# A change to a kernel

A Trainium2 kernel in raw Bass. Each change is traced through the code before it is run; then its result is given, and at the end why.

## The inputs

From the reference program:

~~~python
kernel_name = 'mk_decoder_preln_d2_seqx_r4_c74ec9'
~~~

The reference program's inputs, by name, type and shape:

~~~text
x: float32 [32, 112, 256]
ctx_768: float32 [32, 375, 192]
L0_attn_W_qk: float32 [256, 1024]
L0_attn_b_qk: float32 [1024]
L0_attn_W_v: float32 [256, 512]
L0_attn_b_v: float32 [512]
L0_attn_W_out: float32 [512, 256]
L0_attn_b_out: float32 [256]
L0_attn_ln_gamma: float32 [256]
L0_attn_ln_beta: float32 [256]
L0_xattn_Wq: float32 [256, 256]
L0_xattn_bq: float32 [256]
L0_xattn_Wk: float32 [256, 192]
L0_xattn_bk: float32 [256]
L0_xattn_Wv: float32 [256, 192]
L0_xattn_bv: float32 [256]
L0_xattn_Wo: float32 [256, 256]
L0_xattn_bo: float32 [256]
L0_ffn_gate_w: float32 [256, 8]
L0_ffn_gate_b: float32 [8]
L0_ffn_w1: float32 [8, 256, 1024]
L0_ffn_b1: float32 [8, 1024]
L0_ffn_w2: float32 [8, 1024, 256]
L0_ffn_b2: float32 [8, 256]
L1_attn_ln_g: float32 [256]
L1_attn_ln_b: float32 [256]
L1_attn_W_in: float32 [256, 1152]
L1_attn_b_in: float32 [1152]
L1_attn_W_out: float32 [512, 256]
L1_attn_b_out: float32 [256]
L1_attn_gamma_q: float32 [128]
L1_attn_beta_q: float32 [128]
L1_attn_gamma_k: float32 [128]
L1_attn_beta_k: float32 [128]
L1_xattn_norm_g: float32 [256]
L1_xattn_norm_b: float32 [256]
L1_xattn_tnorm_g: float32 [192]
L1_xattn_tnorm_b: float32 [192]
L1_xattn_Wq: float32 [256, 256]
L1_xattn_bq: float32 [256]
L1_xattn_Wk: float32 [192, 256]
L1_xattn_bk: float32 [256]
L1_xattn_Wv: float32 [192, 256]
L1_xattn_bv: float32 [256]
L1_ffn_router_w: float32 [8, 256]
L1_ffn_w1: float32 [8, 256, 512]
L1_ffn_w2: float32 [8, 512, 256]
~~~

## The kernel

This version passes the check below. Parts that the changes do not touch are left out, as marked.

~~~python
from contextlib import ExitStack
import numpy as np
import concourse.bass as bass
from concourse import mybir
ALU = mybir.AluOpType
ACT = mybir.ActivationFunctionType
F32 = mybir.dt.float32
AX_X = mybir.AxisListType.X
P = 128
EPS = 1e-5
GROUP = 4
ONE = 1
TWO = 2
LAST_STAGE = 7
def wide(ap, axis, n):
    shape = list(ap.shape)
    shape[axis] = n
    return ap.broadcast_to(shape)
class Parts:
    pass
class Chain:
    def __init__(self, eng, sem, before=0, length=None):
        self.eng, self.sem, self.before, self.length, self.n = eng, sem, before, length, 0
# ... lines 24 to 27 left out
    def close(self):
        assert self.length == self.n, (self.length, self.n)
def decoder(nc, d, out):
    B, T, D = d["x"].shape
    NG = B // GROUP
    GT = GROUP * T
    KD = D // P
    NKV = d["ctx_768"].shape[1]
    DC = d["ctx_768"].shape[2]
    KB = 125
    NJ = NKV // KB
    C1 = DC - P
    XH, XD = 16, D // 16
    XU = 4
    SU = XH // XU
    HALF = P // 2
    AH, AD = 8, 64
    E = 8
    SLOTS = 2 * P
    HALVES = (2 * B * T - E) // P + E
    PAIRED = HALVES // 2
    NT = PAIRED + E // 2
    ctx = ExitStack()
    with ctx:
        def sb(name, shape, dt=F32):
            return ctx.enter_context(nc.sbuf_tensor(name, shape, dt))
        stage_sems = []
        def sem(name):
            stage_sems.append(nc.alloc_semaphore(name=name))
            return stage_sems[-1]
        counts = []
        def count(name, start=ONE):
            counts.append((sem(name), start))
            return counts[-1][0]
# ... lines 62 to 70 left out
        psum = ctx.enter_context(nc.psum_tensor("banks", [P, 8, 512], F32))
        bank = [psum[:, i, :] for i in range(8)]
# ... lines 73 to 108 left out
        early = ctx.enter_context(ExitStack())
        def first_stage(name, shape):
            return early.enter_context(nc.sbuf_tensor(name, shape, F32))
# ... lines 112 to 121 left out
        XP = 4
        x_loaded = [sem(f"x_loaded{i}") for i in range(XP)]
# ... lines 124 to 184 left out
        with nc.Block() as block:
            @block.sync
            def _(sp):
                per = B // XP
                for i in range(XP):
                    sp.dma_start(x[:, i * per:(i + 1) * per, :],
                                 d["x"][i * per:(i + 1) * per].rearrange("b t d -> t b d")).then_inc(x_loaded[i], 16)
                for dst, src in setup_loads:
                    sp.dma_start(dst, src, allow_slow_non_contiguous=True).then_inc(loads, 16)
                for dst, src in later_loads:
                    sp.dma_start(dst, src, allow_slow_non_contiguous=True).then_inc(later, 16)
            @block.gpsimd
            def _(pool):
                made = Chain(pool, const_ready)
                made(pool.memset(ident[:], 0.0))
                made(pool.affine_select(out=ident[:], in_=ident[:], compare_op=ALU.not_equal, fill=1.0,
                                        base=0, pattern=[[-1, P]], channel_multiplier=1))
                for n in range(2):
                    wt = xa[n]
                    made(pool.memset(wt.wk[C1:P, 1, :], 0.0))
                    made(pool.memset(wt.wv[C1:P, 1, :], 0.0))
            @block.vector
            def _(dve):
                for b in range(B):
                    if b % (B // XP) == 0:
                        dve.wait_ge(x_loaded[b // (B // XP)], 16)
                    residual_stats(dve, b)
                dve.wait_ge(fold_ps, 1)
                dve.tensor_tensor(w.bo[:], w.bo[:], bank[0][0:T, 0:D], ALU.add)
                dve.tensor_tensor(xa[0].post[:], xa[0].post[:], bank[3][0:T, 0:D], ALU.add)
            @block.tensor
            def _(pe):
                pe.wait_ge(loads, 16 * len(setup_loads))
                for k in range(4):
                    pe.matmul(bank[0][0:T, 0:D], wide(w.bv[:, k:k + 1], 1, T), w.o[:, k, :],
                              start=(k == 0), stop=(k == 3))
                for k in range(KD):
                    last = pe.matmul(bank[3][0:T, 0:D], wide(xa[0].bv[:, k:k + 1], 1, T), xa[0].wo[:, k, :],
                                     start=(k == 0), stop=(k == KD - 1))
                last.then_inc(fold_ps, 1)
# ... lines 225 to 277 left out
        def rows_by_head(act, by_head, ps, rows_ready):
            for n in range(2):
                turned = ps[0:1, n * D:(n + 1) * D].rearrange("o (p h d) -> o h d p", h=2, d=XD)
# ... lines 281 to 309 left out
        def make_rstd_dve(dve, chain, std_ready, std_asked, stats, rs, tmp, double, six=None, width=D):
# ... lines 311 to 314 left out
            dve.sem_inc(std_asked, 1)
# ... lines 316 to 324 left out
        env = Parts()
        env.nc, env.d, env.B, env.T, env.D, env.NG, env.GT, env.KD = (
            nc, d, B, T, D, NG, GT, KD)
        env.NKV, env.DC, env.KB, env.NJ, env.C1, env.XH, env.XD, env.AH = (
            NKV, DC, KB, NJ, C1, XH, XD, AH)
        env.AD, env.E, env.bank, env.x, env.mv, env.rstd, env.ident, env.norm_tmp = (
            AD, E, bank, x, mv, rstd, ident, norm_tmp)
        env.stat6, env.scratch, env.w, env.xa, env.sem, env.count, env.start_counts = (
            stat6, scratch, w, xa, sem, count, start_counts)
        env.psum, env.XU, env.SU, env.HALF = psum, XU, SU, HALF
        env.residual_stats, env.make_rstd_dve, env.make_rstd_act = (
            residual_stats, make_rstd_dve, make_rstd_act)
# ... lines 337 to 351 stand in the diff
        for stage in stages[:LAST_STAGE]:
            stage(env)
# ... lines 354 to 365 stand in the diff
    UNITS = GROUP * 2
    HU = H // 2
    SCORE = (bank[0], bank[1])
    TURNED, PV, OT, Y = bank[2], bank[3], bank[6], bank[7]
# ... lines 370 to 375 left out
    with ExitStack() as st:
        def sb(name, shape):
            return st.enter_context(nc.sbuf_tensor(name, shape, F32))
# ... lines 379 to 383 left out
        xn = sb("sa_xn", [T, GROUP, D])
# ... lines 385 to 395 left out
        count, flag = e.count, sem
        std_asked, std_ready = flag("sa_std_asked"), flag("sa_std_ready")
        pre = flag("sa_pre")
        xn_ready = count("sa_xn_ready")
        xT_ps = count("sa_xT_ps")
        xT_ready = count("sa_xT_ready")
# ... lines 402 to 425 left out
        with nc.Block() as block:
            @block.sync
            def _(sp):
                for b in range(B):
                    sp.wait_ge(c_read, ONE + least(b - CROWS + 1))
                    rows_of = e.d["ctx_768"][b].rearrange("(j p) c -> p j c", p=e.KB)
                    for at in (slice(0, R16), slice(R16, e.KB)):
                        sp.dma_start(crows[at, b % CROWS], rows_of[at]).then_inc(c_loaded[b % CROWS], 16)
            @block.tensor
            def _(pe):
                def job(g, r, j, n):
                    to = JOB[n % 2]
                    if j == "xT":
                        pe.wait_ge(xn_ready, ONE + g * GROUP + GROUP)
# ... lines 440 to 444 left out
                    if j in ("q", "k"):
                        wt, done, ready, to = (w.q, q_ps, q_ready, JOB[0]) if j == "q" else \
                                              (w.k, k_ps, k_ready, JOB[1])
                        if n == 0:
                            pe.wait_ge(xT_ready, ONE + g * KD + KD)
# ... lines 450 to 667 left out
        HALF = 2.0 ** -0.5
# ... lines 669 to 674 left out
            def _(pool):
                e.fold_wide(pool, wide_ready)
            @block.tensor
            def _(pe):
                e.fold_pe(pe, wide_ready)
                e.bias_rows(pe, 0, bank[2], rows_ps)
                pe.wait_ge(rows_ready, 4)
                e.bias_cols(pe, rows, bank[3], cols_ps)
# ... lines 683 to 724 left out
def context_writer(e, layer, first, n, tag, sb):
    nc, sem, bank, ident, d = e.nc, e.sem, e.bank, e.ident, e.d
    H, HD, KB, NJ, NKV, DC, C1, VH = e.XH, e.XD, e.KB, e.NJ, e.NKV, e.DC, e.C1, e.VH
    D = e.D
# ... lines 729 to 737 left out
    halves = sb(tag + "halves", [P, 2, 2, 2, NKV + 1], F32R)
# ... lines 739 to 772 left out
    def sync(sp):
        sp.wait_ge(preset, PRESETS)
        for i in range(min(n, LOADS)):
            load(sp, i)
        done = LOADS
        for i in range(n):
            if layer == 1:
                while done < min(n, i + 2 + LOADS):
                    load(sp, done)
                    done += 1
            store(sp, i)
            if layer == 0 and i + LOADS < n:
                load(sp, i + LOADS)
    def stored(sp):
        for r in range(2):
            sp.wait_ge(k_stored[r], 16 * ((n + 1 - r) // 2))
            sp.wait_ge(v_stored[r], 16 * ((n + 1 - r) // 2))
# ... lines 790 to 797 left out
    def project(pe, i):
# ... lines 799 to 808 left out
        for js, to, done, ready in ((range(2), V01[i % 2], v01_ps, v01_ready),
                                    (range(2, NJ), V2[i % 2], v2_ps, v2_ready)):
            pe.wait_ge(ready, ONE + least(i - 1))
            for j in js:
                at = j % 2 * D
# ... lines 814 to 817 left out
    def tensor(pe, i):
        if layer == 1:
            if i == 0:
                turn(pe, 0)
            if i + 1 < n:
                turn(pe, i + 1)
        project(pe, i)
    def all_read(pe):
        pe.wait_ge(k_low, ONE + 2 * n)
        pe.wait_ge(v01_ready, ONE + n)
        pe.wait_ge(v2_ready, ONE + n)
# ... lines 829 to 852 left out
    def presets(dve):
        dve.memset(v[:], 0.0).then_inc(preset, 1)
        dve.wait_ge(preset, 1)
        dve.memset(v[:, :, :, :, HD:VH], 1.0).then_inc(preset, 1)
        for r in range(2):
            dve.tensor_scalar(halves[:, r, :, :, NKV], ident[:, 0:4].rearrange("p (m l) -> p m l", l=2),
                              0.0, None, ALU.mult).then_inc(preset, 1)
        if layer == 0:
            dve.memset(ctxT[C1:P, :, 1, :], 0.0).then_inc(preset, 1)
        else:
            dve.memset(cnat[:, :, :, DC:CW], 0.0).then_inc(preset, 1)
    def norm(dve, i):
        r = i % LOADS
        dve.wait_ge(ctx_loaded[r], 32 * (i // LOADS) + 32)
        for j in range(NJ):
            row = (first + i) * NJ + j
# ... lines 869 to 887 left out
    c.sync, c.stored, c.tensor, c.all_read = sync, stored, tensor, all_read
    c.scalar, c.presets, c.vector = scalar, presets, vector
    return c
def project_context(e):
    nc, sem, bank = e.nc, e.sem, e.bank
    B = e.B
    with ExitStack() as st:
        def sb(name, shape, dt=F32):
            return st.enter_context(nc.sbuf_tensor(name, shape, dt))
# ... lines 897 to 905 left out
            def _(sp):
                c.sync(sp)
                c.stored(sp)
            @block.tensor
            def _(pe):
                for i in range(B):
                    c.tensor(pe, i)
                    if i == HEADS:
                        pe.wait_ge(fold_chain, e.FOLDS)
                        e.bias_rows(pe, 1, bank[0], rows_ps)
                    if i == COLS:
                        pe.wait_ge(rows_ready, 4)
                        e.bias_cols(pe, rows, bank[1], cols_ps)
            @block.scalar
            def _(act):
                for i in range(B):
                    c.scalar(act, i)
                    if i == ASK:
                        e.make_rstd_act(act, c_std, c_asked, ctmp)
                    if i == HEADS:
                        act.wait_ge(fold_chain, e.FOLDS)
                        e.weights_by_head(act, 1)
                        act.wait_ge(rows_ps, 1)
                        e.rows_by_head(act, rows, bank[0], rows_ready)
                    if i == COLS:
                        act.wait_ge(cols_ps, 1)
                        e.bias_by_head(act, 1, bank[1])
            @block.vector
            def _(dve):
                c.presets(dve)
                for i in range(B):
                    c.vector(dve, i)
                    if i == ASK:
                        chain = Chain(dve, c_chain)
                        e.make_rstd_dve(dve, chain, c_std, c_asked, e.cmv, e.crstd[:], ctmp, False, e.cstat, e.DC)
                        e.fold_dve(dve, fold_chain)
def cross_attention(e, layer):
    nc, sem, psum, bank, x, mv, rstd, ident, d = e.nc, e.sem, e.psum, e.bank, e.x, e.mv, e.rstd, e.ident, e.d
    T, D, B, NG, KD, H, HD = e.T, e.D, e.B, e.NG, e.KD, e.XH, e.XD
    KB, NJ, NKV = e.KB, e.NJ, e.NKV
    HU, SU, HALF = e.XU, e.SU, e.HALF
# ... lines 947 to 951 left out
    SS = SU * NJ
    VW, VH = P // HU, e.VH
# ... lines 954 to 957 left out
    RING = 4
# ... lines 959 to 961 left out
    with ExitStack() as st:
        def sb(name, shape, dt=F32):
            return st.enter_context(nc.sbuf_tensor(n_ + name, shape, dt))
        def count(name):
            return e.count(n_ + name)
        def flag(name):
            return sem(n_ + name)
        xn = sb("xn", [T, D])
# ... lines 970 to 985 left out
        zeroed, made = flag("zeroed"), flag("made")
# ... lines 987 to 989 left out
        xn_ready, xT_ps, xT_ready = count("xn_ready"), count("xT_ps"), count("xT_ready")
# ... lines 991 to 1004 left out
        with nc.Block() as block:
            @block.sync
            def _(sp):
                def load_keys(g, s, half):
# ... lines 1009 to 1013 left out
                    for h in range(2):
                        for again in range(2):
                            at = h * HALF + again * 2 * HD
# ... lines 1017 to 1030 left out
                def load_query(g, s):
# ... lines 1032 to 1034 left out
                    for h in range(2):
                        for l in range(2):
                            for again in range(2):
                                at = h * HALF + (2 * l + again) * HD
# ... lines 1039 to 1060 left out
            def _(pe):
# ... lines 1062 to 1111 left out
                def values(g, u):
# ... lines 1113 to 1117 left out
                    for c in range(NJ):
                        for j in range(HU):
                            at = (c * H + q * HU + j) * VH
# ... lines 1121 to 1145 left out
                def group(g, is_first, last):
                    for i in range(NU * NJ):
                        u, c = divmod(i, NJ)
                        s, at = divmod(i, SS)
# ... lines 1150 to 1180 left out
            def _(act):
                e.make_rstd_act(act, std_ready, std_asked, e.norm_tmp)
                def copy_xT(g, s):
# ... lines 1184 to 1186 left out
                    act.activation(xnT[:].rearrange("p k t -> p (k t)"), JOB[:, 0:KD * T],
                                   ACT.Copy).then_inc(xT_ready, 1)
# ... lines 1189 to 1204 left out
                def group(g, is_first, last):
                    for i in range(NU * NJ):
                        u, c = divmod(i, NJ)
                        s, at = divmod(i, SS)
# ... lines 1209 to 1225 left out
            def _(pool):
                def make_diag(g, u):
                    pool.wait_ge(max_done, ONE + g * (2 * NU) + 2 * (u + 1))
                    pool.wait_ge(st_ps, ONE + since(g, NU * NJ, NJ * (u - RING + 1)))
                    pool.tensor_tensor(diag[:, u % RING], wide(ident[0:T, 0:T].unsqueeze(1), 1, HU),
                                      wide(mx[:, u % RING, :].unsqueeze(2), 2, T), ALU.mult).then_inc(diag_ready, 1)
                def add_post(g, s):
                    b = g * GROUP + s
                    pool.wait_ge(xn_ready, ONE + b + 1)
# ... lines 1235 to 1256 left out
            def _(dve):
                dve.memset(v[:, :, VROW:], 0.0).then_inc(made, 1)
                chain = Chain(dve, pre)
                e.make_rstd_dve(dve, chain, std_ready, std_asked, mv, rstd[:], e.norm_tmp, layer == 1, e.stat6)
                dve.tensor_scalar(ones[:], ident[0:T, 0:KB], 0.0, 1.0, ALU.mult, ALU.add).then_inc(made, 1)
                def norm_x(g, s):
                    b = g * GROUP + s
                    dve.wait_ge(xT_ps, ONE + b)
                    dve.tensor_scalar(xn[:], x[:, b, :], mv[:, b, 0:1], rstd[:, bass.ds(b, 1)],
                                      ALU.subtract, ALU.mult).then_inc(xn_ready, 1)
                def split_q(g, s):
# ... lines 1268 to 1270 left out
                    dve.tensor_tensor(q_all[:], JOB[:, 0:KD * T].rearrange("p (m t) -> p m t", t=T),
                                      wide(a.bq[:].unsqueeze(2), 2, T), ALU.add).then_inc(q_ready, 1)
# ... lines 1273 to 1305 left out
                def group(g, is_first, last):
                    for i in range(NU * NJ):
                        u, c = divmod(i, NJ)
                        s, at = divmod(i, SS)
# ... lines 1310 to 1333 left out
def experts(e, layer):
    nc, sem, bank, x, mv, rstd, ident, d = e.nc, e.sem, e.bank, e.x, e.mv, e.rstd, e.ident, e.d
    T, D, B, NG, GT, KD, E = e.T, e.D, e.B, e.NG, e.GT, e.KD, e.E
    n_ = f"f{layer}_"
    w1_d, w2_d = d[f"L{layer}_ffn_w1"], d[f"L{layer}_ffn_w2"]
    FF = w1_d.shape[2]
    NF = FF // P
    BIG = 3.0e38
    SLOTS = e.SLOTS
# ... lines 1343 to 1349 stand in the diff
        def count(name, start=ONE):
# ... lines 1351 to 1358 stand in the diff
        xn_ready, xT_ps, xT_ready = count("xn_ready"), count("xT_ps"), count("xT_ready")
# ... lines 1360 to 1369 stand in the diff
            logit = tmp("logit", [T, B, E])
            iota_i = tmp("iota_i", [T, NI], mybir.dt.int32)
            iota = tmp("iota", [T, NI])
            before = tmp("before", [T, T])
            ones = tmp("ones", [T, T])
            t0, one1, one2 = tmp("t0", [T, B, E]), tmp("one1", [T, B, E]), tmp("one2", [T, B, E])
            both = tmp("both", [T, B, E])
            num = tmp("num", [T, B, E])
            run = tmp("run", [T, 2, B, E])
            top = tmp("top", [T, 6, B])
            steps = tmp("steps", [T, E, STEPS])
            tiles = tmp("tiles", [T, 2, E])
            tend = tmp("tend", [T, 2, 2, E])
            jump = tmp("jump", [T, E])
# ... lines 1384 to 1390 stand in the diff
            with nc.Block() as block:
                @block.sync
                def _(sp):
                    gate = d["L0_ffn_gate_w"] if layer == 0 else d["router_T"]
                    with nc.allow_non_contiguous_dma(reason="eight columns of the gate"):
# ... lines 1396 to 1411 stand in the diff
                    made(pool.iota(iota_i[:], pattern=[[1, NI]], base=0, channel_multiplier=0))
                    made(pool.memset(ones[:], 1.0))
# ... lines 1414 to 1421 stand in the diff
                    def turn_in(g):
                        pe.wait_ge(xn_ready, ONE + g * GROUP + GROUP)
                        if g >= 2:
                            pe.wait_ge(xT_ready, ONE + (g - 1) * KD)
# ... lines 1426 to 1430 left out
                    def gate(g):
                        pe.wait_ge(xT_ready, ONE + (g + 1) * KD)
# ... lines 1433 to 1441 left out
                    for g in range(NG):
                        if g + 1 < NG:
                            turn_in(g + 1)
                        gate(g)
                    pe.wait_ge(chosen, 1)
                    pe.wait_ge(const_made, 4)
# ... lines 1448 to 1453 stand in the diff
                    for g in range(NG):
                        for k in range(KD):
                            act.wait_ge(xT_ps, ONE + g * KD + k + 1)
                            if g >= 2:
                                act.wait_ge(logit_ps, ONE + g - 1)
                            act.activation(xTg[:, g % 2, k, :], bank[g % 2 * KD + k][:, 0:GT], ACT.Copy)\
                               .then_inc(xT_ready, 1)
                    act.wait_ge(exp_asked, 1)
                    act.activation(top[:, 2, :], top[:, 2, :], ACT.Exp).then_inc(exp_done, 1)
                @block.vector
                def _(dve):
# ... lines 1465 to 1467 left out
                    def normed(g):
                        for s in range(GROUP):
                            b = g * GROUP + s
                            dve.tensor_scalar(xn[:, b, :], x[:, b, :], mv[:, b, 0:1], rstd[:, b:b + 1],
                                              ALU.subtract, ALU.mult).then_inc(xn_ready, 1)
# ... lines 1473 to 1481 left out
                    normed(0)
                    normed(1)
                    for g in range(NG):
                        if g + 2 < NG:
# ... lines 1486 to 1494 stand in the diff
                    def first_of_max(values, value, index, onehot):
                        link(dve.tensor_reduce(top[:, value, :], values, AX_X, ALU.max))
                        link(dve.tensor_tensor(t0[:], values, over_experts(value), ALU.is_equal))
                        link(dve.tensor_scalar(t0[:], t0[:], -float(E), float(E), ALU.mult, ALU.add))
                        link(dve.tensor_tensor(t0[:], t0[:], iw, ALU.add))
                        link(dve.tensor_reduce(top[:, index, :], t0[:], AX_X, ALU.min))
                        link(dve.tensor_tensor(onehot[:], iw, over_experts(index), ALU.is_equal))
# ... lines 1502 to 1506 left out
                    dve.sem_inc(chosen, 1)
                    link(dve.tensor_tensor(top[:, 2, :], top[:, 3, :], top[:, 0, :], ALU.subtract))
                    dve.sem_inc(exp_asked, 1)
# ... lines 1510 to 1516 left out
                    at, step = 0, 1
                    while step < B:
# ... lines 1519 to 1521 left out
                        at, step = 1 - at, 2 * step
# ... lines 1523 to 1556 left out
                    link(dve.tensor_tensor(num[:], run[:, at], num[:], ALU.subtract))
                    nf = num[:].rearrange("t b n -> t (b n)")
                    link(dve.tensor_tensor(nf, nf, bank[6][0:T, 0:B * E], ALU.add))
                    link(dve.tensor_tensor(far[:], num[:], wide(pairs.unsqueeze(1), 1, B), ALU.is_ge))
                    link(dve.tensor_tensor(far[:], far[:], wide(jump[:].unsqueeze(1), 1, B), ALU.mult))
                    link(dve.tensor_tensor(num[:], num[:], wide(single.unsqueeze(1), 1, B), ALU.add))
                    link(dve.tensor_tensor(num[:], num[:], far[:], ALU.add))
# ... lines 1564 to 1570 stand in the diff
        x_slots = tile_sb("x_slots", [P, 2, NS, D])
        xT = tile_sb("xT", [P, 2, KD, SLOTS])
        w1 = tile_sb("w1", [P, 2, KD, FF])
        w2 = tile_sb("w2", [P, 2, NF, D])
        b1 = tile_sb("b1", [P, 2, NF])
# ... lines 1576 to 1594 stand in the diff
                for r in range(2):
                    tile(i * 2 + r, i, r)
            for n in range((PAIRED - 1) // 2 * 2, NT):
# ... lines 1598 to 1625 stand in the diff
                    sp.wait_ge(y_ready, TWO + n - 1)
                    expert = sp.value_load(owner[0:1, bass.ds(n, 1)], min_val=0, max_val=E - 1)
                    one = bass.ds(expert, 1)
                    sp.dma_start(w1[:, r], w1_d[one].rearrange("o (k p) f -> p (o k) f", p=P))\
                      .then_inc(w_loaded[r], 16)
                    sp.dma_start(w2[:, r], w2_d[one].rearrange("o (k p) n -> p (o k) n", p=P))\
                      .then_inc(w_loaded[r], 16)
                    if layer == 0:
# ... lines 1634 to 1661 stand in the diff
                            at = (k * NS + j) * P
                            last = pe.transpose(bank[0][:, at:at + P], x_slots[:, r, j, k * P:(k + 1) * P],
                                                ident[:])
                    last.then_inc(turned, 1)
                def tile(n, i, r):
                    width = halves(n) * P
# ... lines 1668 to 1675 left out
                    if after(n, i, r):
                        turn(*after(n, i, r))
                    pe.wait_ge(y_ready, TWO + n - 1)
                    for j in range(halves(n)):
                        for f in range(NF):
                            if j == 0:
                                pe.wait_ge(h_raw if layer == 0 else h_ready, ONE + n * NF + f + 1)
# ... lines 1683 to 1692 stand in the diff
            def _(act):
                def copy_xT(n, i, r):
                    act.wait_ge(turned, TWO + n + 1)
                    width = halves(n) * P
                    act.activation(xT[:, r, :, 0:width],
                                   bank[0][:, 0:KD * SLOTS].rearrange("p (k s) -> p k s", s=SLOTS)[:, :, 0:width],
                                   ACT.Copy).then_inc(xT_copied, 1)
                def tile(n, i, r):
                    width = halves(n) * P
                    for f in range(NF):
                        act.wait_ge(up_ps, ONE + n * NF + f + 1)
                        act.wait_ge(down_ps, ONE + n)
                        if layer == 0:
                            act.activation(hT[:, f, 0:width], bank[1 + f % 3][:, 0:width], ACT.Gelu,
                                           bias=b1[:, r, f:f + 1]).then_inc(h_raw, 1)
                        else:
# ... lines 1709 to 1717 stand in the diff
            def _(dve):
                def tile(n, i, r):
                    width = halves(n) * P
                    if layer == 1:
                        for f in range(NF):
# ... lines 1723 to 1726 left out
                    dve.wait_ge(y_free, TWO + n - 1)
                    for j in range(halves(n)):
                        ps = bank[4 + 2 * r + j][:, 0:D]
                        if layer == 0:
                            last = dve.tensor_tensor(y[:, r, j, :], ps, b2[:, r, :], ALU.add)
# ... lines 1732 to 1750 stand in the diff
                @block.sync
                def _(sp):
                    late.sync(sp)
# ... lines 1754 to 1793 stand in the diff
    EE = 512
    NE = EE // P
    with ExitStack() as st:
        def sb(name, shape):
            return st.enter_context(nc.sbuf_tensor("ga_" + name, shape, F32))
        def count(name):
            return e.count("ga_" + name)
        def flag(name):
            return sem("ga_" + name)
        rstd1 = sb("rstd1", [T, B])
        xn = sb("xn", [T, GROUP, D])
# ... lines 1805 to 1813 left out
        xn_ready, xT_ps, xT_ready = count("xn_ready"), count("xT_ps"), count("xT_ready")
# ... lines 1815 to 1824 left out
        with nc.Block() as block:
            @block.tensor
            def _(pe):
                def turn_in(g):
                    pe.wait_ge(xn_ready, ONE + g * GROUP + GROUP)
# ... lines 1830 to 1840 left out
                def base(g):
                    pe.wait_ge(xT_ready, ONE + g * KD + KD)
# ... lines 1843 to 1855 left out
                def scores(g):
                    pe.wait_ge(qk_ready, ONE + g * 2 + 2)
                    for s in range(GROUP):
                        at = slice(s * T, (s + 1) * T)
                        last = pe.matmul(bank[3][0:T, at], kT[:, at], qT[:, at], start=True, stop=True)
                    last.then_inc(a_ps, 1)
                def attend(g):
                    pe.wait_ge(a_ready, ONE + g + 1)
                    pe.wait_ge(v_ready, ONE + g * GROUP + GROUP)
                    for m in range(NE):
                        if m >= 2:
                            pe.wait_ge(u_ready, ONE + g * NE + m + 1)
                        for s in range(GROUP):
                            at = slice(s * T, (s + 1) * T)
# ... lines 1870 to 1913 left out
            def _(act):
                e.make_rstd_act(act, std1, asked1, e.norm_tmp)
                e.make_rstd_act(act, std2, asked2, e.norm_tmp)
                def copy_xT(g):
                    for k in range(KD):
# ... lines 1919 to 1921 left out
                        act.activation(xnT[:, g % 2, k, :], bank[k][:, 0:GT], ACT.Copy).then_inc(xT_ready, 1)
                def silu_z(g):
                    act.wait_ge(z_ps, ONE + g + 1)
                    act.wait_ge(qk_ready, ONE + g * 2)
                    act.activation(zT[:], bank[2][:, 0:GT], ACT.Silu, bias=w.b_in_u[:, 8:9]).then_inc(z_ready, 1)
# ... lines 1927 to 1934 left out
                def relu(g):
                    act.wait_ge(a_ps, ONE + g + 1)
                    act.wait_ge(av_ps, ONE + g * NE)
                    act.activation(aT[:], bank[3][0:T, 0:GT], ACT.Relu, scale=1.0 / T).then_inc(a_relu, 1)
# ... lines 1939 to 1958 left out
            def _(pool):
                for g in range(NG):
                    pool.wait_ge(xn1_ready, ONE + g * GROUP + GROUP)
                    pool.tensor_tensor(xn1[:], xn1[:], wide(w.b_out[:].unsqueeze(1), 1, GROUP), ALU.add)\
                        .then_inc(xn1_based, 1)
# ... lines 1964 to 2055 left out
~~~

## The check

Each version is built for the chip and then run in the instruction-level simulator with its race detector on. The run must end, and the outputs must be finite and agree with the reference within bounds. A version can fail by a data race, a semaphore race, a deadlock, NaN or inf, wrong values, a read of memory that it has not written, or a refusal by the build. The simulator fills memory that was never written with NaN and refuses most reads of bytes that still belong to an earlier tile. The race detector takes semaphore waits and drains, with what follows from them, as order. Queue order serves between TensorE's matmuls and transposes, except in the row-tile case below; on another engine it does not order a compute instruction's write after an earlier compute instruction's read, whatever the distance. It also counts as data races, when nothing orders them, two engines on one PSUM bank and 32-partition quadrant, reads included; two matmuls from different row tiles of one tiling mode into one bank and quadrant; and two Pool instructions in which different Q7 cores both read or both write the same 16 partitions, the cores being counted from each operand's start partition. A wait on an engine's compute instruction covers its earlier compute instructions. Most reads of SBUF or PSUM bytes last written under another tensor's name are refused, padding included.

## Change 1, to the kernel above

~~~diff
--- before.py
+++ after.py
@@ -337,15 +337,16 @@
         env.k_halves = nc.dram_tensor("k_halves", [B, 2, 2, P, NKV + 1], F32, kind="Internal").ap()
         env.v_rows = nc.dram_tensor("v_rows", [B, P, NJ * XH * (XD + 1)], F32, kind="Internal").ap()
         env.q_halves = nc.dram_tensor("q_halves", [2, 2, 2, P, T], F32, kind="Internal").ap()
-        slot_x = nc.dram_tensor("slot_x", [(NT + PAIRED) * P, D], F32, kind="Internal").ap()
-        slot_y = nc.dram_tensor("slot_y", [(NT + PAIRED) * P, D], F32, kind="Internal").ap()
+        env.x_rows = nc.dram_tensor("x_rows", [ONE + B * T, D], F32, kind="Internal").ap()
+        env.y_rows = nc.dram_tensor("y_rows", [ONE + 2 * B * T + (NT + PAIRED) * P, D], F32, kind="Internal").ap()
+        env.out = out
         env.cstat = cstat
         env.cmv, env.crstd, env.VH = cmv, crstd, XD + 1
         env.fold_wide, env.fold_pe, env.fold_dve, env.FOLDS = fold_wide, fold_pe, fold_dve, FOLDS
         env.bias_rows, env.rows_by_head, env.bias_cols = bias_rows, rows_by_head, bias_cols
         env.bias_by_head, env.weights_by_head = bias_by_head, weights_by_head
         env.later, env.later_n = later, 16 * len(later_loads)
-        env.slot_x, env.slot_y, env.SLOTS, env.NT, env.PAIRED = slot_x, slot_y, SLOTS, NT, PAIRED
+        env.SLOTS, env.NT, env.PAIRED = SLOTS, NT, PAIRED
         end_stage()
         stages = [self_attention, project_context, lambda e: cross_attention(e, 0), lambda e: experts(e, 0),
                   gated_attention, lambda e: cross_attention(e, 1), lambda e: experts(e, 1)]
@@ -354,12 +355,6 @@
             end_stage()
             if stage is self_attention:
                 early.close()
-        stored = sem("out_stored")
-        with nc.Block() as block:
-            @block.sync
-            def _(sp):
-                sp.dma_start(out.rearrange("b t d -> t b d"), x[:]).then_inc(stored, 16)
-                sp.wait_ge(stored, 16)
 def self_attention(e):
     nc, sem, bank, x, mv, rstd, ident, w = e.nc, e.sem, e.bank, e.x, e.mv, e.rstd, e.ident, e.w
     T, D, B, NG, GT, KD, H, HD = e.T, e.D, e.B, e.NG, e.GT, e.KD, e.AH, e.AD
@@ -1343,7 +1338,10 @@
     NS = SLOTS // P
     NT, PAIRED = e.NT, e.PAIRED
     STEPS = -(-B * T // SLOTS)
-    NI = max(NT, STEPS, E)
+    NQ = NS * PAIRED + NT - PAIRED
+    NI = max(NT, STEPS, E, P)
+    ROUND = 2.0 ** 23
+    PARTS = 4
     with ExitStack() as st:
         def sb(name, shape, dt=F32):
             return st.enter_context(nc.sbuf_tensor(n_ + name, shape, dt))
@@ -1351,8 +1349,8 @@
             return e.count(n_ + name, start)
         def flag(name):
             return sem(n_ + name)
-        xn = sb("xn", [T, B, D])
-        where = sb("where", [T, 2, B], mybir.dt.uint32)
+        came = sb("came", [P, NQ], mybir.dt.uint32)
+        goes = sb("goes", [P, NQ], mybir.dt.uint32)
         share = sb("share", [T, 2, B])
         owner = sb("owner", [1, NT], mybir.dt.int32)
         gate_loads, std_asked, std_ready, pre = flag("gate_loads"), flag("std_asked"), flag("std_ready"), flag("pre")
@@ -1360,10 +1358,11 @@
         logit_ps, logit_read = count("logit_ps"), count("logit_read")
         const_made, exp_asked, exp_done = flag("const_made"), flag("exp_asked"), flag("exp_done")
         top_chain, chosen, rank_ps = flag("top_chain"), flag("chosen"), flag("rank_ps")
-        cleared = flag("cleared")
+        rows_out, spread, slots_ps = flag("rows_out"), flag("spread"), flag("slots_ps")
         with ExitStack() as inner:
             def tmp(name, shape, dt=F32):
                 return inner.enter_context(nc.sbuf_tensor(n_ + name, shape, dt))
+            xn = tmp("xn", [T, B, D])
             xTg = tmp("xTg", [P, 2, KD, GT])
             gw = tmp("gate_w", [P, KD, E])
             gb = tmp("gate_b", [T, E])
@@ -1384,7 +1383,13 @@
             far = tmp("far", [T, B, E])
             own = tmp("own", [1, 2, NT, E])
             own1 = tmp("own1", [1, 3, NT])
-            zero = tmp("zero", [P, 7 * D]) if layer == 0 else None
+            zero = tmp("zero", [1, D])
+            row_i = tmp("row_i", [T, 2, B], mybir.dt.int32)
+            row = tmp("row", [T, 2 * B])
+            column, line = tmp("column", [T, 2 * B]), tmp("line", [T, 2 * B])
+            is_column, is_line = tmp("is_column", [T, 2 * B, NQ]), tmp("is_line", [T, 2 * B, P])
+            lower = tmp("lower", [P, NQ])
+            spare_i, spare = tmp("spare_i", [P, NQ], mybir.dt.int32), tmp("spare", [P, NQ])
             with_bias = layer == 0
             gate_dmas = 2 if with_bias else 1
             e.start_counts()
@@ -1396,16 +1401,13 @@
                         sp.dma_start(gw[:], gate.rearrange("(k p) n -> p k n", p=P)).then_inc(gate_loads, 16)
                     if with_bias:
                         sp.dma_start(gb[:], d["L0_ffn_gate_b"].partition_broadcast(T)).then_inc(gate_loads, 16)
-                    if layer == 0:
-                        sp.wait_ge(const_made, 5)
-                        rows_ = e.slot_x.rearrange("(p r) c -> p (r c)", p=P)
-                        width = (NT + PAIRED) * D
-                        n = 0
-                        for at in range(0, width, 7 * D):
-                            w_ = min(7 * D, width - at)
-                            sp.dma_start(rows_[:, at:at + w_], zero[:, 0:w_]).then_inc(cleared, 16)
-                            n += 1
-                        sp.wait_ge(cleared, 16 * n)
+                    sp.wait_ge(const_made, 7)
+                    sp.dma_start(e.x_rows[0:ONE], zero[:]).then_inc(rows_out, 16)
+                    for g in range(NG):
+                        sp.wait_ge(xn_ready, ONE + g * GROUP + GROUP)
+                        sp.dma_start(e.x_rows[ONE + g * GT:ONE + (g + 1) * GT].rearrange("(s t) c -> t s c", t=T),
+                                     xn[:, g * GROUP:(g + 1) * GROUP, :]).then_inc(rows_out, 16)
+                    sp.wait_ge(rows_out, 16 * (NG + 1))
                 @block.gpsimd
                 def _(pool):
                     made = Chain(pool, const_made)
@@ -1414,8 +1416,9 @@
                     made(pool.memset(before[:], 1.0))
                     made(pool.affine_select(out=before[:], in_=before[:], compare_op=ALU.is_gt, fill=0.0,
                                             base=0, pattern=[[1, T]], channel_multiplier=-1))
-                    if layer == 0:
-                        made(pool.memset(zero[:], 0.0))
+                    made(pool.iota(row_i[:], pattern=[[B * T, 2], [T, B]], base=ONE, channel_multiplier=1))
+                    made(pool.iota(spare_i[:], pattern=[[P, NQ]], base=ONE + 2 * B * T, channel_multiplier=1))
+                    made(pool.memset(zero[:], 0.0))
                 @block.tensor
                 def _(pe):
                     pe.wait_ge(gate_loads, 16 * gate_dmas)
@@ -1448,6 +1451,13 @@
                     marks = both[:].rearrange("t b n -> t (b n)")
                     pe.matmul(bank[6][0:T, 0:B * E], before[:], marks, start=True, stop=True)
                     pe.matmul(bank[7][0:T, 0:B * E], ones[:], marks, start=True, stop=True).then_inc(rank_ps, 1)
+                    pe.wait_ge(xT_ready, ONE + NG * KD)
+                    for n in range(2 * B):
+                        if n % (2 * B // PARTS) == 0:
+                            pe.wait_ge(spread, n // (2 * B // PARTS) + 1)
+                        last = pe.matmul(bank[0][:, 0:NQ], is_line[:, n, :], is_column[:, n, :],
+                                         start=(n == 0), stop=(n == 2 * B - 1))
+                    last.then_inc(slots_ps, 1)
                 @block.scalar
                 def _(act):
                     e.make_rstd_act(act, std_ready, std_asked, e.norm_tmp)
@@ -1486,9 +1496,11 @@
                             normed(g + 2)
                         read_logits(g)
                     dve.wait_ge(logit_read, ONE + NG)
-                    dve.wait_ge(const_made, 4)
+                    dve.wait_ge(const_made, 6)
                     link = Chain(dve, top_chain)
                     link(dve.tensor_copy(iota[:], iota_i[:]))
+                    link(dve.tensor_copy(spare[:], spare_i[:]))
+                    link(dve.tensor_copy(row[:], row_i[:].rearrange("t c b -> t (c b)")))
                     iw = wide(iota[:, 0:E].unsqueeze(1), 1, B)
                     def over_experts(row):
                         return wide(top[:, row, :].unsqueeze(2), 2, E)
@@ -1564,7 +1576,31 @@
                     for c, onehot in enumerate((one1, one2)):
                         link(dve.tensor_tensor(t0[:], num[:], onehot[:], ALU.mult))
                         link(dve.tensor_reduce(top[:, c, :], t0[:], AX_X, ALU.add))
-                        link(dve.tensor_copy(where[:, c, :], top[:, c, :]))
+                    slot = top[:, 0:2, :].rearrange("t c b -> t (c b)")
+                    link(dve.tensor_scalar(column[:], slot, 1.0 / P, 0.5 / P - 0.5, ALU.mult, ALU.add))
+                    link(dve.tensor_scalar(column[:], column[:], ROUND, None, ALU.add))
+                    link(dve.tensor_scalar(column[:], column[:], -ROUND, None, ALU.add))
+                    link(dve.scalar_tensor_tensor(out=line[:], in0=column[:], scalar=-float(P), in1=slot,
+                                                  op0=ALU.mult, op1=ALU.add))
+                    per = 2 * B // PARTS
+                    for n in range(PARTS):
+                        at = slice(n * per, (n + 1) * per)
+                        link(dve.tensor_tensor(is_line[:, at], wide(iota[:, 0:P].unsqueeze(1), 1, per),
+                                               wide(line[:, at].unsqueeze(2), 2, P), ALU.is_equal))
+                        link(dve.tensor_tensor(is_column[:, at], wide(iota[:, 0:NQ].unsqueeze(1), 1, per),
+                                               wide(column[:, at].unsqueeze(2), 2, NQ), ALU.is_equal))
+                        link(dve.tensor_tensor(is_column[:, at], is_column[:, at],
+                                               wide(row[:, at].unsqueeze(2), 2, NQ), ALU.mult))
+                        dve.sem_inc(spread, 1)
+                    dve.wait_ge(slots_ps, 1)
+                    link(dve.scalar_tensor_tensor(out=spare[:], in0=bank[0][:, 0:NQ], scalar=0.5, in1=spare[:],
+                                                  op0=ALU.is_lt, op1=ALU.mult))
+                    link(dve.tensor_tensor(spare[:], spare[:], bank[0][:, 0:NQ], ALU.add))
+                    link(dve.tensor_copy(goes[:], spare[:]))
+                    link(dve.tensor_scalar(lower[:], bank[0][:, 0:NQ], B * T + 0.5, -float(B * T), ALU.is_gt,
+                                           ALU.mult))
+                    link(dve.tensor_tensor(lower[:], lower[:], bank[0][:, 0:NQ], ALU.add))
+                    link(dve.tensor_copy(came[:], lower[:]))
         tiles_done = st.enter_context(ExitStack())
         def tile_sb(name, shape, dt=F32):
             return tiles_done.enter_context(nc.sbuf_tensor(n_ + name, shape, dt))
@@ -1576,19 +1612,14 @@
         b2 = tile_sb("b2", [P, 2, D])
         hT = tile_sb("hT", [P, NF, SLOTS])
         y = tile_sb("y", [P, 2, NS, D])
-        SENT = 8
-        scattered = [flag(f"scattered{i}") for i in range(SENT)]
         w_loaded = [flag("w_even"), flag("w_odd")]
         x_loaded = [flag("x_even"), flag("x_odd")]
-        y_stored, y_free = flag("y_stored"), count("y_free", TWO)
+        y_stored, y_free = [flag("y_even_stored"), flag("y_odd_stored")], count("y_free", TWO)
         turned, y_ready = count("turned", TWO), count("y_ready", TWO)
         xT_copied = count("xT_copied")
         up_ps, h_raw, h_ready = count("up_ps"), count("h_raw"), count("h_ready")
         down_ps = count("down_ps")
         W_DMAS = 4 if layer == 0 else 2
-        NOW = 14
-        if layer == 0:
-            early = context_writer(e, 1, 0, NOW, "c_", tile_sb)
         e.start_counts()
         def all_tiles(eng, tile):
             with eng.Fori(0, (PAIRED - 1) // 2) as i:
@@ -1598,28 +1629,40 @@
                 tile(n, n // 2, n % 2)
         def halves(n):
             return 1 if type(n) is int and n >= PAIRED else NS
-        def first_row(n):
-            return n * SLOTS if halves(n) == NS else PAIRED * SLOTS + (n - PAIRED) * P
+        def slots_of(n, j):
+            return NS * n + j if halves(n) == NS else NS * PAIRED + n - PAIRED
+        def loaded(n, i, r):
+            return i * (16 * NS) + 16 * NS if halves(n) == NS else sum(16 * halves(m) for m in range(r, n + 1, 2))
         def after(n, i, r):
             return None if type(n) is int and n + 1 == NT else (n + 1, i + r, 1 - r)
         with nc.Block() as block:
             @block.gpsimd
             def _(pool):
-                for i in range(2 * B):
-                    b, c = divmod(i, 2)
-                    if i >= SENT:
-                        pool.wait_ge(scattered[i % SENT], 16 * (i // SENT))
-                    pool.indirect_dma_start(
-                        out=e.slot_x, out_offset=bass.IndirectOffsetOnAxis(ap=where[:, c, b:b + 1], axis=0),
-                        in_=xn[:, b, :], in_offset=None).then_inc(scattered[i % SENT], 16)
-                def tile(n, i, r):
+                def gather(n):
+                    pool.wait_ge(turned, TWO + max(n - 1, 0))
+                    for j in range(halves(n)):
+                        at = slots_of(n, j)
+                        pool.indirect_dma_start(
+                            out=x_slots[:, n % 2, j, :], out_offset=None, in_=e.x_rows,
+                            in_offset=bass.IndirectOffsetOnAxis(ap=came[:, at:at + 1], axis=0))\
+                            .then_inc(x_loaded[n % 2], 16)
+                def scatter(n):
                     pool.wait_ge(y_ready, TWO + n + 1)
-                    js = halves(n)
-                    pool.dma_start(e.slot_y[bass.ds(first_row(n), js * P), :].rearrange("(j p) c -> p j c", p=P),
-                                   y[:, r, 0:js]).then_inc(y_stored, 16)
-                    pool.wait_ge(y_stored, n * 16 + 16)
-                    pool.sem_inc(y_free, 1)
-                all_tiles(pool, tile)
+                    for j in range(halves(n)):
+                        at = slots_of(n, j)
+                        pool.indirect_dma_start(
+                            out=e.y_rows, out_offset=bass.IndirectOffsetOnAxis(ap=goes[:, at:at + 1], axis=0),
+                            in_=y[:, n % 2, j, :], in_offset=None).then_inc(y_stored[n % 2], 16)
+                gather(0)
+                gather(1)
+                for n in range(NT):
+                    if n + 2 < NT:
+                        gather(n + 2)
+                    scatter(n)
+                    if n >= 1:
+                        pool.wait_ge(y_stored[(n - 1) % 2], sum(16 * halves(m) for m in range((n - 1) % 2, n, 2)))
+                        pool.sem_inc(y_free, 1)
+                pool.wait_ge(y_stored[(NT - 1) % 2], sum(16 * halves(m) for m in range((NT - 1) % 2, NT, 2)))
             @block.sync
             def _(sp):
                 def weights(n, i, r):
@@ -1634,28 +1677,15 @@
                         sp.dma_start(b1[:, r], d["L0_b1_cols"][one].rearrange("o p f -> p (o f)"))\
                           .then_inc(w_loaded[r], 16)
                         sp.dma_start(b2[:, r], wide(d["L0_ffn_b2"][one], 0, P)).then_inc(w_loaded[r], 16)
-                def rows_in(n, i, r):
-                    sp.wait_ge(turned, TWO + n - 1)
-                    js = halves(n)
-                    sp.dma_start(x_slots[:, r, 0:js], e.slot_x[bass.ds(first_row(n), js * P), :].rearrange(
-                        "(j p) c -> p j c", p=P)).then_inc(x_loaded[r], 16)
                 def tile(n, i, r):
                     if after(n, i, r):
-                        rows_in(*after(n, i, r))
                         weights(*after(n, i, r))
                 weights(0, 0, 0)
-                if layer == 0:
-                    early.sync(sp)
-                for r in range(SENT):
-                    sp.wait_ge(scattered[r], 16 * (2 * B // SENT))
-                rows_in(0, 0, 0)
                 all_tiles(sp, tile)
-                if layer == 0:
-                    early.stored(sp)
             @block.tensor
             def _(pe):
                 def turn(n, i, r):
-                    pe.wait_ge(x_loaded[r], i * 16 + 16)
+                    pe.wait_ge(x_loaded[r], loaded(n, i, r))
                     pe.wait_ge(xT_copied, ONE + n)
                     for k in range(KD):
                         for j in range(halves(n)):
@@ -1683,10 +1713,6 @@
                             last = pe.matmul(bank[4 + 2 * r + j][:, 0:D], hT[:, f, j * P:(j + 1) * P],
                                              w2[:, r, f, :], start=(f == 0), stop=(f == NF - 1))
                     last.then_inc(down_ps, 1)
-                if layer == 0:
-                    for m in range(NOW):
-                        early.tensor(pe, m)
-                    early.all_read(pe)
                 turn(0, 0, 0)
                 all_tiles(pe, tile)
             @block.scalar
@@ -1709,9 +1735,6 @@
                             act.activation(hT[:, f, 0:width], bank[1 + f % 3][:, 0:width], ACT.Relu).then_inc(h_raw, 1)
                     if after(n, i, r):
                         copy_xT(*after(n, i, r))
-                if layer == 0:
-                    for m in range(NOW):
-                        early.scalar(act, m)
                 copy_xT(0, 0, 0)
                 all_tiles(act, tile)
             @block.vector
@@ -1732,19 +1755,14 @@
                         else:
                             last = dve.tensor_copy(y[:, r, j, :], ps)
                     last.then_inc(y_ready, 1)
-                if layer == 0:
-                    early.presets(dve)
-                    for m in range(NOW):
-                        early.vector(dve, m)
                 all_tiles(dve, tile)
-        RING = 8
+        RING = 3
+        tiles_done.close()
+        near = sb("near", [T, RING, 2, GROUP, D])
+        collected = [flag(f"collected{i}") for i in range(RING)]
+        added, out_stored = flag("added"), flag("out_stored")
         if layer == 0:
-            tiles_done.close()
-        near = sb("near", [T, RING, 2, D])
-        collected = [flag(f"collected{i}") for i in range(RING)]
-        added = flag("added")
-        if layer == 0:
-            late = context_writer(e, 1, NOW, B - NOW, "d_", sb)
+            late = context_writer(e, 1, 0, B, "d_", sb)
             e.start_counts()
         with nc.Block() as block:
             if layer == 0:
@@ -1754,40 +1772,45 @@
                     late.stored(sp)
                 @block.tensor
                 def _(pe):
-                    for m in range(B - NOW):
+                    for m in range(B):
                         late.tensor(pe, m)
                 @block.scalar
                 def _(act):
-                    for m in range(B - NOW):
+                    for m in range(B):
                         late.scalar(act, m)
+            else:
+                @block.sync
+                def _(sp):
+                    for g in range(NG):
+                        sp.wait_ge(added, 2 * GROUP * (g + 1))
+                        sp.dma_start(e.out[g * GROUP:(g + 1) * GROUP].rearrange("b t d -> t b d"),
+                                     x[:, g * GROUP:(g + 1) * GROUP, :]).then_inc(out_stored, 16)
+                    sp.wait_ge(out_stored, 16 * NG)
             @block.gpsimd
             def _(pool):
-                for b in range(B):
-                    if b >= RING:
-                        pool.wait_ge(added, 2 * (b - RING + 1))
+                for g in range(NG):
+                    if g >= RING:
+                        pool.wait_ge(added, 2 * GROUP * (g - RING + 1))
                     for c in range(2):
-                        pool.indirect_dma_start(
-                            out=near[:, b % RING, c, :], out_offset=None, in_=e.slot_y,
-                            in_offset=bass.IndirectOffsetOnAxis(ap=where[:, c, b:b + 1], axis=0))\
-                            .then_inc(collected[b % RING], 16)
+                        first = ONE + c * (B * T) + g * GT
+                        pool.dma_start(near[:, g % RING, c], e.y_rows[first:first + GT].rearrange(
+                            "(s t) d -> t s d", t=T)).then_inc(collected[g % RING], 16)
             @block.vector
             def _(dve):
                 link = Chain(dve, added)
                 if layer == 0:
                     late.presets(dve)
                 for b in range(B):
-                    dve.wait_ge(collected[b % RING], 32 * (b // RING + 1))
+                    if layer == 0:
+                        late.vector(dve, b)
+                    g, s = divmod(b, GROUP)
+                    dve.wait_ge(collected[g % RING], 32 * (g // RING + 1))
                     for c in range(2):
-                        link(dve.scalar_tensor_tensor(out=x[:, b, :], in0=near[:, b % RING, c, :],
+                        link(dve.scalar_tensor_tensor(out=x[:, b, :], in0=near[:, g % RING, c, s, :],
                                                       scalar=share[:, c, b:b + 1], in1=x[:, b, :], op0=ALU.mult,
                                                       op1=ALU.add))
                     if layer == 0:
                         e.residual_stats(dve, b)
-                        if b % 2 == 1:
-                            late.vector(dve, b // 2)
-                if layer == 0:
-                    for m in range(B // 2, B - NOW):
-                        late.vector(dve, m)
 def gated_attention(e):
     nc, sem, bank, x, mv, rstd, ident, w = e.nc, e.sem, e.bank, e.x, e.mv, e.rstd, e.ident, e.w
     T, D, B, NG, GT, KD = e.T, e.D, e.B, e.NG, e.GT, e.KD
~~~

### Trace

1. The hunks, in order.
 - DRAM: `slot_x`/`slot_y` go; `x_rows` [1+B*T, D] and `y_rows` [1+2BT+(NT+PAIRED)*P, D] come.
 - The final output block goes; the output store moves to the end of `experts(e, 1)`.
 - `NQ`, `NI`, `ROUND`, `PARTS` are set. `came`, `goes` [P, NQ] replace `where`; `xn` moves to the inner scope.
 - Semaphores `rows_out`, `spread`, `slots_ps`; new inner tiles `row_i`, `row`, `column`, `line`, `is_column`, `is_line`, `lower`, `spare_i`, `spare`.
 - Sync clears row 0 and stores `xn`; Pool adds two iotas and a memset; PE adds 2B matmuls into `bank[0]`; DVE computes columns, lines and index tables.
 - Tile loop: Pool gathers x and scatters y by index, `y_stored` becomes two semaphores, the early context writer goes.
 - Tail: `RING = 3` groups, plain loads from `y_rows`, full late writer, output stores.

2. Sizes. B, T and D are set by `B, T, D = d["x"].shape`. `KD * SLOTS` columns of one bank point to KD = 2, D = 256. `range(B // 2, B - NOW)` with NOW = 14 suggests B = 32. Taking T = 64 as an example: HALVES = 4088//128 + 8 = 39, PAIRED = 19, NT = 23, NQ = 38 + 4 = 42. The findings below do not depend on T. `y_rows` has 1+4096+5376 rows; the largest spare index is 1+4096+41*128+127 = 9472, inside 9473 rows. SBUF totals cannot be formed: other tiles are left out. `is_line` adds 32 KiB and `is_column` about 10.5 KiB per partition, in the inner scope only.

3. Constants. Does `const_made` reach 7? `made` links iota, ones, before, affine_select, row_i, spare_i, zero: seven. DVE waits for 6, which covers `row_i` and `spare_i`; sync waits for 7, which covers `zero`. Closed.

4. Row stores. Sync waits `xn_ready, ONE + g*GROUP + GROUP`, then copies group g. The DVE fills each `xn[:, b]` once, so nothing rewrites it. `rows_out` gets 16*(NG+1), and that is waited for before the block ends and before `xn` is freed. Closed.

5. PSUM. Does the matmul into `bank[0]` collide with ScalarE's copies? `pe.wait_ge(xT_ready, ONE + NG*KD)` waits for all of them. DVE reads `bank[0]` only after `slots_ps`. `start=(n == 0)` opens one group of 64 matmuls, the last incrementing `slots_ps`. `spread` is waited at 1, 2, 3, 4, and the DVE increments it four times after linked operations. `Chain.__call__` is left out, but `chosen` is raised in the same pattern. Operands: `is_line[:, n, :]` is [T, 128], `is_column[:, n, :]` is [T, 42], output [128, 42]. Legal.

6. Row numbers. `row_i` = 1 + c*B*T + b*T + t, so 1..4096. If exactly one pair meets a slot, `bank[0][line, column]` equals that row. `lower` takes B*T from values above B*T+0.5, giving 1..2048, inside `x_rows`. An empty slot reads 0, hence the zero row. `goes` gets the spare row for an empty slot. All are exact in fp32 provided column and line are right.

7. Does the column come out as floor(slot/128)? The lines are `column = slot/128 + 0.5/128 - 0.5`, then `+ ROUND`, then `- ROUND`, each written to an fp32 tile, with `ROUND = 2.0 ** 23`. The Trainium skill's VectorE page states fp32 compute.
 - Slot 128: 1 + 0.00390625 - 0.5 = 0.50390625. Adding 8388608 lands where spacing is 1, giving 8388609, so column 1. Right.
 - Slot 5375: 41.49609375 becomes 41. Right.
 - Slot 64: 0.00390625 becomes 0. Right.
 - Slot 0: -0.49609375. The sum 8388607.50390625 lies below 2^23, where fp32 spacing is 0.5. It rounds to 8388607.5, and subtracting 2^23 leaves -0.5, not 0.
 - Slot 31: 31.5/128 - 0.5 = -0.25390625. The sum ...607.74609375 is nearer to .5, so again -0.5.
 - Slot 32: -0.24609375. The sum ...607.75390625 is nearer to 608, so 0.
 Slots 0 to 31 therefore get column -0.5 and line = slot + 64.

8. Does anything repair that? `is_column` compares with `iota[:, 0:NQ]`, integers from 0: -0.5 equals none of them. All of `is_column[t, n, :]` is 0 for these pairs, so the matmul adds 0. `bank[0][0:32, 0]` stays 0. `came` there is row 0, and `goes` there is the spare row 4097 + p.

9. Are slots 0..31 ever occupied? The lines that build tile starts are left out, but the old `where` was a row of `slot_x`, and the old `first_row(n) = n * SLOTS` put tile 0 at rows 0..255. With far more pairs than 8 half tiles can hold, paired tiles must be used, and tile 0 starts at slot 0 with its expert's first ranks. So 32 real (token, choice) pairs are lost.

10. Consequence. For each lost pair the row 1 + c*B*T + b*T + t of `y_rows` is named by no `goes` entry. The tail reads every row: `pool.dma_start(near[:, g % RING, c], e.y_rows[first:first + GT]...)`. In layer 0 nothing earlier has written `y_rows`: the only writers are the scatters. The simulator holds NaN there. `scalar_tensor_tensor` multiplies it by `share` and adds it to `x[:, b, :]`, so the residual becomes NaN and passes through later stages to the output.

11. Pool gathers. gather(n+2) waits `turned, TWO + n + 1`, met once turn(n) is done, so `x_slots[n%2]` is free. `loaded`: in the loop i*32+32; at n = 18, ten even paired tiles give 320. The next same-parity gather starts only after the turn that followed the wait. No semaphore race.

12. `y`. DVE tile n waits `y_free, TWO + n - 1`, meaning tiles 0..n-2 are stored; Pool raises it for n-1 during step n, after `y_stored[(n-1)%2]`. Tile n+1's wait is met in step n, after scatter(n), which needs only `y_ready` of n. No cycle. The last wait covers tile NT-1, and tile NT-2 is waited in the last step.

13. Tail. Group g reuses `near[g % 3]` after `added` reaches 8*(g-2), the eight operations per group of g-3. `collected` expects 32 per use. The output store waits 8*(g+1) and is waited for at 16*NG. Closed.

14. Weighing. Synchronisation and shapes close. The rounding fault is certain on any schedule: the first 32 slots miss their column, their `y_rows` rows remain unwritten, and layer 0's combine reads them. Strictly this is also a read of unwritten memory, but it is a DRAM tensor filled with NaN that a DMA carries onward, so NaN is the expected form of the failure. Space in the inner scope remains a small unknown.

Verdict before the run: it produces NaN or inf (chance of passing: 7 in 100).

### Result

The version produced NaN or inf.

~~~text
NonfiniteError: y_rows has 3584 nan elements, 3.125%
~~~

## Trying a fix

Step 7 found it. The message counts 114688 elements; at D = 256 that is 448 rows, likely one group's first load with T = 112. Its 3584 NaN elements are 14 whole rows, fitting step 7's 32 lost pairs, the other 18 likely being second choices.

~~~diff
--- before.py
+++ after.py
@@ -1341,5 +1341,5 @@
     NQ = NS * PAIRED + NT - PAIRED
     NI = max(NT, STEPS, E, P)
-    ROUND = 2.0 ** 23
+    ROUND = 1.5 * 2.0 ** 23
     PARTS = 4
     with ExitStack() as st:
~~~

Around 12582912 the fp32 spacing is 1 on both sides, so slots 0 to 31 round to column 0 and line = slot. Slot values lie 1/256 or more away from a tie, so the other columns stay as they were. No count or space changes. The risk left is a later fault in layer 1, the output stores or the context writer that the early NaN hid; the waits appear closed. Chance of passing: 88 in 100.

The patched version passed the check.

The pass confirms that the shifted constant closes the fault and that no second fault lay behind it in the check; the patched version was not run on a chip. The patch cures the rounding itself, adds no wait and gives up nothing of the change. The split of the lost pairs between first and second choices rests on left-out ranking lines.

## Why change 1 failed

The rule is fp32 rounding, with the fp32 compute of the Trainium skill's VectorE page: adding `ROUND` is sure to round to an integer only where the sum stays at or above 2^23, and a negative operand took it below. Before the change no column was computed: `where` held the slot itself, and the zeroing loop filled `slot_x`.

By the same fp32 arithmetic a chip would also drop the 32 pairs and combine leftover DRAM bytes (not run).

The trace in hindsight. The forecast was right. Steps 7 and 8 decided it, and their rounding boundary between slots 31 and 32 recounts correctly. Step 2's T = 64 was a guess; the message implies T = 112. Step 6, "so 1..4096", is therefore false: with the guessed B = 32 it is 1..7168, and "1..2048" is 1..3584. Step 2's example `NQ` of 42 becomes 66 and `is_column` 16.5 KiB; its `y_rows` has 15617 rows and its largest spare index is 15616, still inside. Step 5's "[128, 42]" becomes [128, 66], and step 11's "n = 18 ... 320" becomes n = 30 with 512. Step 8's spare row "4097 + p" is false for the same reason: it is 7169 + p. Step 10, "the residual becomes NaN and passes through later stages to the output", is false of the run: the message names `y_rows` itself. Step 14's "that a DMA carries onward" is false in the same way. Step 9 rested on left-out tile-start lines; the result supports it. The patched version's pass settles the space doubt.

To carry over. When a floor is made by adding and subtracting 2^23 in fp32, test the smallest inputs: a slightly negative operand takes the sum below 2^23, where spacing is 0.5, so the result need not be an integer.
